# A change to a kernel

A Trainium2 kernel in raw Bass. Each change is traced through the code before it is run; then its result is given, and at the end why.

## The inputs

From the reference program:

~~~python
kernel_name = 'mk_prb_d1_jaxref_r4_4993da'
_drawn_inputs = setup_inputs
def setup_inputs(seed: int=0):
    np.random.seed(seed)
    _w = jnp.asarray
    def _L0_attn_setup():
        import jax, jax.numpy as jnp
        import numpy as np
        EMBED_DIM = 256
        NUM_HEADS = 16
        HEAD_DIM = EMBED_DIM // NUM_HEADS
        LN_EPS = 1e-05
        def _layernorm(x, g, b):
            mu = jnp.mean(x, axis=-1, keepdims=True)
            var = jnp.mean(jnp.square(x - mu), axis=-1, keepdims=True)
            return (x - mu) * jax.lax.rsqrt(var + LN_EPS) * g + b
        key = jax.random.key(seed)
        ks = jax.random.split(key, 5)
        N, L, C = (32, 577, EMBED_DIM)
        x = jax.random.normal(ks[0], (N, L, C), dtype=jnp.float32)
        ln1_g = jnp.ones((C,), dtype=jnp.float32)
        ln1_b = jnp.zeros((C,), dtype=jnp.float32)
        w_in = jax.random.normal(ks[1], (3 * C, C), dtype=jnp.float32) * C ** (-0.5)
        b_in = jax.random.normal(ks[2], (3 * C,), dtype=jnp.float32) * 0.02
        w_out = jax.random.normal(ks[3], (C, C), dtype=jnp.float32) * C ** (-0.5)
        b_out = jax.random.normal(ks[4], (C,), dtype=jnp.float32) * 0.02
        return {'x': x, 'ln1_g': ln1_g, 'ln1_b': ln1_b, 'w_in': w_in, 'b_in': b_in, 'w_out': w_out, 'b_out': b_out}
    _L0_attn_in = _L0_attn_setup()
    def _L0_ffn_setup():
        import jax, jax.numpy as jnp
        import numpy as np
        EMB = 256
        FF = 4 * EMB
        def _ternary(w):
            scale = jnp.maximum(jnp.mean(jnp.abs(w)), 1e-08)
            w_t = jnp.clip(jnp.round(w / scale), -1.0, 1.0)
            return w + jax.lax.stop_gradient(w_t - w)
        key = jax.random.key(seed)
        kx, k1, k2, kb1, kb2 = jax.random.split(key, 5)
        x = jax.random.normal(kx, (4, 512, EMB), dtype=jnp.float32)
        lim1 = 1.0 / np.sqrt(EMB)
        lim2 = 1.0 / np.sqrt(FF)
        W1 = jax.random.uniform(k1, (FF, EMB), jnp.float32, -lim1, lim1)
        b1 = jax.random.uniform(kb1, (FF,), jnp.float32, -lim1, lim1)
        W2 = jax.random.uniform(k2, (EMB, FF), jnp.float32, -lim2, lim2)
        b2 = jax.random.uniform(kb2, (EMB,), jnp.float32, -lim2, lim2)
        return {'x': x, 'W1': W1, 'b1': b1, 'W2': W2, 'b2': b2}
    _L0_ffn_in = _L0_ffn_setup()
    _d = {'L0_attn_x': _L0_attn_in['x'], 'L0_attn_ln1_g': _L0_attn_in['ln1_g'], 'L0_attn_ln1_b': _L0_attn_in['ln1_b'], 'L0_attn_w_in': _L0_attn_in['w_in'], 'L0_attn_b_in': _L0_attn_in['b_in'], 'L0_attn_w_out': _L0_attn_in['w_out'], 'L0_attn_b_out': _L0_attn_in['b_out'], 'L0_ffn_W1': _L0_ffn_in['W1'], 'L0_ffn_b1': _L0_ffn_in['b1'], 'L0_ffn_W2': _L0_ffn_in['W2'], 'L0_ffn_b2': _L0_ffn_in['b2']}
    _x0 = _d['L0_attn_x']
    _d['L0_attn_x'] = jax.random.normal(jax.random.fold_in(jax.random.key(seed), 1), (2, 2048, 256), dtype=_x0.dtype)
    del _x0
    return _d
def setup_inputs(seed=0):
    import zlib
    import numpy as np
    out = dict(_drawn_inputs(seed))
    spreads = {'L0_attn_ln1_g': (1.0, 0.6), 'L0_attn_ln1_b': (0.0, 0.8)}
    factors = {'L0_attn_w_in': 8.0,
     'L0_attn_b_in': 8.0,
     'L0_attn_w_out': 8.0,
     'L0_attn_b_out': 64.0,
     'L0_ffn_b1': 25.32,
     'L0_ffn_b2': 64.0}
    for name, (base, spread) in spreads.items():
        noise = np.random.default_rng([zlib.crc32(name.encode()), seed]).standard_normal(out[name].shape)
        drawn = base * np.exp(spread * noise) if base else spread * noise
        out[name] = jnp.asarray(drawn.astype(out[name].dtype))
    for name, factor in factors.items():
        out[name] = (out[name] * factor).astype(out[name].dtype)
    return out
~~~

## The kernel

This version passes the check below. Parts that the changes do not touch are left out, as marked.

~~~python
from contextlib import ExitStack
import concourse.bass as bass
from concourse import mybir
F32 = mybir.dt.float32
F16 = mybir.dt.float16
I32 = mybir.dt.int32
ALU = mybir.AluOpType
ACT = mybir.ActivationFunctionType
AX = mybir.AxisListType
ds = bass.ds
P = 128
EPS = 1e-5
BANK = 512
ROT = 3
ROWS = 48
KROWS = 50
TILE = 64
TOP = 2.0 ** 12
SHIFT = 2.0 ** 15
EXPONENT = 0x7F800000
XS = 256.0
HTOP = 2.0 ** 14
AHEAD = 2
STEPS = 4
WARM = 16
PERIOD = "BBAPBBAPBBAPBBAP"
def wait(eng, sem, value):
    if not isinstance(value, int) or value > 0:
        eng.wait_ge(sem, value)
def attention_ffn(nc, x, cols, rows, w_qv, w_o, w_1, w_2, ident, out):
    NB, L, C = x.shape
    FF = w_1.shape[1] // (C // P)
    D = 16
    H = C // D
    NH = NB * H
    KC = C // P
    KF = FF // P
    NBLK = L // P
    NCH = L // BANK
    TG = BANK // P
    NT = NB * L // P
    NG = NT // TG
    HC = P // D
    NPER = NBLK // 2
    NA = NBLK * (NCH // 2)
    NE = NBLK * NCH
    W = 2 * BANK
    HALF = BANK // 2
    SCALE = 1.0 / float(D) ** 0.5
# ... lines 50 to 52 left out
    q_dram = nc.dram_tensor("q_parts", (2, C, NB * L), F16, kind="Internal").ap()
    o_dram = nc.dram_tensor("o_heads", (NH, NCH, 2 * D, BANK), F32, kind="Internal").ap()
    r_dram = nc.dram_tensor("o_recip", (NH, NCH, BANK), F32, kind="Internal").ap()
    ctx = ExitStack()
    with ctx:
        def sb(name, shape, dt=F32):
            return ctx.enter_context(nc.sbuf_tensor(name, shape, dt))
        def sem(name):
            return ctx.enter_context(nc.semaphore(name))
# ... lines 62 to 84 left out
        nhalf = sb("nhalf", [P, 2])
        expo = sb("minus_half", [P, 2, TG])
        gabs = sb("g_abs", [P, KC])
        babs = sb("b_abs", [P, KC])
# ... lines 89 to 96 left out
        unsig = sb("sigma_inverse", [P, 1])
        esc = sb("exp_scale", [P, 1])
        hs = sb("hidden_scale", [P, 1])
        hu = sb("hidden_unscale", [P, 1])
        vsc = sb("v_scale", [P, 1])
        vun = sb("v_unscale", [P, 1])
        gq_col = sb("sigma_g", [P, KC])
        gv_col = sb("v_scale_g", [P, KC])
        bqe_col = sb("bq_with_b", [P, KC])
        sbq_col = sb("sigma_bq", [P, KC])
        bv2 = sb("scaled_bv", [P, 2, C])
        bv_abs = sb("bv_abs", [P, C])
        bq_abs = sb("bq_abs", [P, C])
        ready = sb("table_ready", [P, 1])
        bv_sum = sb("bv_with_b", [P, C])
        vbound_row = sb("v_bound_row", [P, C])
        obound = sb("out_bound", [P, 1])
        ofloor = sb("out_floor", [P, 1])
        oinv = sb("out_floor_inverse", [P, 1])
        osc = sb("wo_scale", [P, 1])
        yun = sb("y_unscale", [P, 1])
        xn = sb("xn", [P, TG, C])
        zn = sb("zn", [P, TG, C])
        stats = sb("stats", [P, TG, 6])
        mv = sb("mean_var", [P, TG, 2])
        carrier = sb("wait_carrier", [P, 1])
        veps = sb("var_eps", [P, 2, TG])
        rstd = sb("rstd", [P, 2, TG])
        x1 = sb("x1", [P, KC, BANK], F16)
        x2 = sb("x2", [P, KC, BANK], F16)
        z1 = sb("z1", [P, KC, BANK], F16)
        z2 = sb("z2", [P, KC, BANK], F16)
        scr = sb("weight_scratch", [P, 4, BANK])
        below_sb = sb("below_half", [P, 4, BANK])
        wl = sb("wo_last", [P, C + 1])
        r_last = sb("recip_last", [P, NBLK])
        qp = sb("q_split", [P, KC, 2, BANK], F16)
        hid = sb("hidden", [P, KF, BANK])
        below = below_sb[:, :, :].rearrange("p i n -> p (i n)")
        scratch = [scr[:, n, :].rearrange("p (k c) -> p k c", k=KC) for n in range(4)]
        absq, absv, wqs, wvs = scratch
        wos, abso = absq, absv
        hp = [w[:, :].bitcast(F16).rearrange("p (f n) -> p f n", f=KF) for w in (w1, w2)]
        resid = sb("resid", [P, NT, C])
        v_all = sb("v_all", [P, NT, C])
        key = [sb(f"key{i}", [P, L], F16) for i in range(ROT)]
        qry = [sb(f"qry{i}", [P, L], F16) for i in range(ROT)]
        vst = sb("v_ones", [P, NBLK, 2 * D])
        prob = [w1, w2]
        part_max = [sb(f"part_max{i}", [P, NBLK, 2]) for i in range(2)]
        neg_max = sb("neg_max", [P, NBLK])
        max_rest = sb("max_rest", [P, NBLK])
        unit = sb("shift_unit", [P, NBLK])
        max_split = sb("max_split", [P, 2, NBLK], F16)
        max_rows = sb("max_rows", [2 * NBLK, P], F16)
        o_sb = sb("o_evacuated", [P, BANK])
        def flat(t):
            return t[:, :, :].rearrange("p a b -> p (a b)")
        def f32(t, n):
            return flat(t).bitcast(F32)[:, n * BANK:(n + 1) * BANK]
        pieces = [(0, H), (H, H + HC), (H + HC, NH - 1)]
        spread = [t[:, :, :, :].rearrange("p a b c -> p (a b c)").bitcast(F32) for t in (wqp, wvp)] + [wq.rearrange("p k c -> p (k c)")]
        shapes = [((h1 - h0) * L // n, n) for (h0, h1), n in zip(pieces, (2 * P, P, P))]
        sums = [t[0:r, 0:n] for t, (r, n) in zip(spread, shapes)]
        rsum = [t[0:r, 2 * P:2 * P + n] for t, (r, n) in zip(spread, shapes)]
        NT0 = KC * NCH
        NTILE = NT0 + NCH
        HR = P - D
        o_tile = [below_sb[:, n, :] for n in range(4)]
        r_tile = [scr[:, n, :] for n in range(4)]
        o_rest = [flat(t)[0:HR, n * BANK:(n + 1) * BANK] for t in (xn, zn) for n in range(2)]
        r_rest = [f32(t, n)[0:HR, :] for t in (w1t, w2t) for n in range(2)]
        on = [hid[:, n, :].bitcast(F16).rearrange("p (s n) -> p s n", s=2) for n in range(NT0)] + [x1, x2, z1, z2]
        on_rest = [scr[0:HR, n, :].bitcast(F16).rearrange("p (s n) -> p s n", s=2) for n in range(NCH)]
        o_last = [qp[:, k, :, :].rearrange("p s n -> p (s n)").bitcast(F32) for k in range(2)]
        def o_parts(g, k):
            if g < NCH:
                return on[KC * g + k]
            return on_rest[g - NCH] if k else on[NT0 + g - NCH]
        ps = ctx.enter_context(nc.psum_tensor("ps", [P, 8 * BANK], F32))
        def bank(b, n=1):
            return ps[:, b * BANK:(b + n) * BANK]
# ... lines 179 to 190 left out
        py = [bank(2), bank(3)]
# ... lines 192 to 221 left out
        s_q = sem("q_psum")
        s_qa = sem("q_part1")
        s_q2 = sem("q_part2")
        s_qs = sem("q_stored")
        s_v = sem("v_psum")
        s_vd = sem("v_done")
        s_h = sem("hidden_psum")
        s_g = sem("gelu_done")
        s_h1 = sem("hidden_part1")
        s_h2 = sem("hidden_part2")
        s_f = sem("ffn_psum")
        s_ra = sem("resid_ffn_added")
        s_lh = sem("first_half_loaded")
        s_ld = [sem(f"head_loaded{i}") for i in range(ROT)]
        s_a = sem("pass_a")
        s_r = sem("row_max")
        s_m = sem("max_dve")
        s_mp = sem("max_split_pool")
        s_mt = sem("max_transposed")
        s_mc = sem("max_copied")
        s_mr = sem("max_rows_in_place")
        s_b = sem("pass_b")
        s_e = sem("exp_done")
        s_vs = sem("v_staged")
        s_pv = sem("pv_done")
        s_o = sem("o_evacuated")
        s_os = sem("o_stored")
        s_wl = sem("wo_last_loaded")
        s_wz = sem("wo_last_zeroed")
        s_oa = sem("wo_abs")
        s_ob = sem("out_bound_psum")
        s_od = sem("out_scale")
        s_ow = sem("wo_scaled")
        s_op = sem("wo_part2")
        s_sl = sem("sums_loaded")
        s_rc = sem("recip_done")
        s_rw = sem("recip_stored")
        s_ol = [sem(f"o_pair_loaded{i}") for i in range(2)]
        s_on = sem("o_normalised")
        s_kl = [sem(f"o_rest_loaded{j}") for j in range(NCH)]
        s_kp = sem("o_rest_parts")
        s_kn = sem("o_rest_normalised")
        s_y = sem("y_psum")
        s_yd = sem("y_added")
        s_yl = sem("y_last_psum")
        s_lr = sem("last_recip")
        s_ld2 = sem("y_last_added")
        s_out = sem("out_stored")
        BETWEEN = (0, 1, 3, 5)
        BETWEEN_LAST = (1, 2, 3, 4, 5, 6)
        ROWS_AT = (2, 1, 1, 0)
        ROWS_AT_LAST = (2, 2, 2, 0)
        EARLY = 6
        HALF_GROUPS = NG // NB // 2
        HALF_STEPS = NBLK // 2
        assert HALF_STEPS + len(BETWEEN) * (NG - 1 - NG // NB) + EARLY + len(BETWEEN_LAST) == NA
        assert HALF_STEPS == len(BETWEEN) * HALF_GROUPS
        def row_step(h, a):
            if h:
                return a // 2, a % 2
            if a < HALF_STEPS:
                return a, 0
            if a < 2 * HALF_STEPS:
                return a - HALF_STEPS, 1
            return a // 2, a % 2
        def tile(c):
            return TILE * (c % 2)
        def a_step(eng, h, v, a):
            pair = pa[a % 2]
            wait(eng, s_r, NA * h + a - 1)
            blk, side = row_step(h, a)
            for j in range(2):
                c = 2 * side + j
                r = tile(c)
                mm = eng.matmul(pair[:, j * BANK:(j + 1) * BANK], key[v][r:r + ROWS, blk * P:(blk + 1) * P],
                                qry[v][r:r + ROWS, c * BANK:(c + 1) * BANK], start=True, stop=True)
            mm.then_inc(s_a, 1)
        MAX_AT = 56
        EVAC_AT = 4
        TURNS = NE + 1
        assert ROT * TURNS % len(pb) == 0
        def ring_bank(k, i, last):
            return pb[(TURNS * k + i + (i >= MAX_AT and not last)) % len(pb)]
        def max_bank(k):
            return pb[(TURNS * ((k + ROT - 1) % ROT) + MAX_AT) % len(pb)][:, 0:P // 2].bitcast(F16)
        def max_transpose(eng, h, k):
            eng.wait_ge(s_mp, 2 * h + 2)
            wait(eng, s_e, NE * (h - 1) + MAX_AT - len(pb) + 1)
            eng.transpose(max_bank(k)[0:2 * NBLK, 0:P], max_split[:, :, :].rearrange("p s k -> p (s k)"), idh[:, :]).then_inc(s_mt, 1)
        def pv_half(eng, h, kb, x):
# ... lines 312 to 314 left out
            if x == 0 or whole:
# ... lines 316 to 318 left out
                if kb == 0:
                    wait(eng, s_o, h)
            c0, c1 = (0, BANK) if whole else (x * HALF, (x + 1) * HALF)
            for c in range(NCH):
                mm = eng.matmul(pv[32 * c:32 * c + 2 * D, c0:c1], vst[:, kb, :],
                                prob[kb % 2][:, c * BANK + c0:c * BANK + c1], start=(kb == 0), stop=(kb == NBLK - 1 and x == 1))
            if x:
                mm.then_inc(s_pv, 1)
        def b_chunk(eng, h, v, kb, c):
# ... lines 328 to 332 left out
            elif MAX_AT <= i < MAX_AT + len(pb) - 1:
                eng.wait_ge(s_e, NE * h + i - len(pb) + 2)
            else:
                wait(eng, s_e, NE * h + i - len(pb) + 1)
            r = tile(c)
            eng.matmul(ring_bank(v, i, False), key[v][r:r + KROWS, kb * P:(kb + 1) * P],
                       qry[v][r:r + KROWS, c * BANK:(c + 1) * BANK], start=True, stop=True).then_inc(s_b, 1)
        def pe_head(eng, j, k):
# ... lines 341 to 344 left out
            for q in range(NPER):
                steps = iter([(1 if q + AHEAD < NPER else 2, STEPS * ((q + AHEAD) % NPER) + n) for n in range(STEPS)])
                for what in PERIOD:
                    if what == "B":
# ... lines 349 to 352 left out
                    elif what == "P":
# ... lines 354 to 357 left out
                        kb, x = kb + x, 1 - x
                    else:
                        ahead, a = next(steps)
                        if left >= ahead:
# ... lines 362 to 364 left out
        def last_at(n):
            return [m for m in range(NBLK) if min(m // TG * TG + TG + 1 + m % TG, NBLK) == n]
        def last_chunk(eng, i):
            h, v = NH - 1, (NH - 1) % ROT
            kb, c = i % NBLK, i // NBLK
            if i == 0:
                eng.wait_ge(s_mr, 32 * (h + 1))
            eng.wait_ge(s_e, NE * h + i - len(pb) + 1)
            r = tile(i)
            eng.matmul(ring_bank(v, i, True), key[v][r:r + KROWS, kb * P:(kb + 1) * P],
                       qry[v][r:r + KROWS, c * BANK:(c + 1) * BANK], start=True, stop=True).then_inc(s_b, 1)
        def pv_block(eng, n):
            h, c, k0 = NH - 1, n // TG, n % TG * NCH
            eng.wait_ge(s_e, NE * h + NCH * (n + 1))
            if n == 0 or n == 2:
                eng.wait_ge(s_vs, 2 * h + 1 + n // 2)
            if k0 == 0:
                eng.wait_ge(s_o, h + max(0, c - 1))
            for j in range(NCH):
                mm = eng.matmul(pv_last[c % 2][32 * j:32 * j + 2 * D, :], vst[:, k0 + j, :],
                                prob[n % 2][:, j * BANK:(j + 1) * BANK], start=(k0 == 0), stop=(k0 == NBLK - NCH))
            mm.then_inc(s_pv, 1)
        def project(eng, n, j):
            g, t = n // 2, 2 * (n % 2) + j
            if j == 0:
                if n == 0:
                    eng.wait_ge(s_op, 1)
                if g < NCH:
                    eng.wait_ge(s_on, 3 * KC * (g + 1))
                else:
                    eng.wait_ge(s_on, 3 * (NT0 + g - NCH + 1))
                    eng.wait_ge(s_kn, g - NCH + 1)
                wait(eng, s_yd, n - 1)
            terms = [(k, a, b) for k in range(KC) for a, b in ((0, 0), (1, 0), (0, 1))]
            for m, (k, a, b) in enumerate(terms):
                rows = HR if g >= NCH and k else P
                mm = eng.matmul(py[n % 2][:, j * C:(j + 1) * C], o_parts(g, k)[0:rows, a, t * P:(t + 1) * P],
                                wop[0:rows, b, k, :], start=(m == 0), stop=(m == len(terms) - 1))
            if j:
                mm.then_inc(s_y, 1)
        def project_last(eng, m):
            c, t = m // TG, m % TG
            eng.wait_ge(s_o, NH + c)
            if m < 3 * TG:
                wait(eng, s_ld2, m)
            eng.matmul(pl[m][:, 0:C + 1], o_last[c % 2][:, t * P:(t + 1) * P], wl[:, :], start=True, stop=True).then_inc(s_yl, 1)
        def pe_last(eng):
            eng.wait_ge(s_r, NA * NH)
            eng.wait_ge(s_wl, 16 * 2 * NCH)
            for n in range(NBLK):
                for j in range(2):
                    last_chunk(eng, NCH * n + j)
                if n:
                    pv_block(eng, n - 1)
                else:
                    for x in range(2):
                        pv_half(eng, NH - 2, NBLK - 1, x)
                for j in range(2, NCH):
                    last_chunk(eng, NCH * n + j)
                for j in range(2):
                    project(eng, n, j)
                for m in last_at(n):
                    project_last(eng, m)
            pv_block(eng, NBLK - 1)
            for m in last_at(NBLK):
                project_last(eng, m)
        NPC = 4
        block = ctx.enter_context(nc.Block())
        @block.sync
        def _(sp):
            def load_x(g):
                sp.dma_start(resid[:, g * TG:(g + 1) * TG, :], x_v[g]).then_inc(s_x[g], 16)
            load_x(0)
            sp.dma_start(wqv[:, :, :, :].rearrange("p i k c -> p (i k c)"), w_qv).then_inc(s_wqv, 16)
            sp.dma_start(w2[:, :], w_2).then_inc(s_w[1], 16)
            load_x(1)
            sp.dma_start(wo[:, :, :].rearrange("p k c -> p (k c)"), w_o).then_inc(s_wo, 16)
            for g in range(2, NG):
                load_x(g)
            sp.wait_ge(s_pc, NPC)
            pads = [(k, r) for k in key for r in (ROWS, TILE + ROWS)]
            for k, r in pads[1:]:
                sp.dma_start(k[r:r + 2, :], key[0][ROWS:KROWS, :]).then_inc(s_pad, 16)
            sp.wait_ge(s_wz, 1)
            sp.wait_ge(s_sg, 8)
            for j in range(NCH):
                sp.dma_start(wl[32 * j:32 * j + D, 0:C], w_o[P - D:P, (KC - 1) * C:KC * C]).then_inc(s_wl, 16)
                sp.dma_start(wl[32 * j + D:32 * j + D + 1, C:C + 1], vsc[0:1, 0:1]).then_inc(s_wl, 16)
            def store_q(g):
                sp.wait_ge(s_q2, KC * (g + 1))
                for k in range(KC):
                    sp.dma_start(q_dram[:, k * P:(k + 1) * P, g * BANK:(g + 1) * BANK].rearrange("s p n -> p s n"),
                                 qp[:, k, :, :]).then_inc(s_qs, 16)
            def load_columns(h, v, c0, n, s):
                b, hh = h // H, h % H
                src = q_dram[:, ds(hh * D, D), ds(b * L + c0, n)]
                k, q = key[v][:, c0:c0 + n], qry[v][:, c0:c0 + n]
                for r in (0, TILE):
                    sp.dma_start(k[r:r + 2 * D, :], src).then_inc(s, 16)
                    sp.dma_start(k[r + 2 * D:r + 3 * D, :], src[0]).then_inc(s, 16)
                    sp.dma_start(q[r:r + 2 * D, :], src[0:1].to_broadcast((2, D, n))).then_inc(s, 16)
                    sp.dma_start(q[r + 2 * D:r + 3 * D, :], src[1]).then_inc(s, 16)
            def load_head(h, v):
                load_columns(h, v, 0, L, s_ld[v])
            def max_rows_in(h, v):
                sp.wait_ge(s_mc, h + 1)
                for r in (0, TILE):
                    sp.dma_start(qry[v][r + ROWS:r + KROWS, :].rearrange("s (k p) -> s k p", p=P), max_rows[:, :]).then_inc(s_mr, 16)
            def store_o(h):
                sp.wait_ge(s_o, h + 1)
                sp.dma_start(o_dram[h].rearrange("c r n -> (c r) n"), o_sb[:, :]).then_inc(s_os, 16)
            sp.wait_ge(s_pad, 16 * (2 * ROT - 1))
            for g in range(HALF_GROUPS):
                store_q(g)
            sp.wait_ge(s_qs, 16 * KC * HALF_GROUPS)
            load_columns(0, 0, 0, L // 2, s_lh)
            for g in range(HALF_GROUPS, NG // NB):
                store_q(g)
            sp.wait_ge(s_qs, 16 * KC * NG // NB)
            load_columns(0, 0, L // 2, L // 2, s_ld[0])
            for h in range(1, ROT):
                load_head(h, h)
            for g in range(NG // NB, NG):
                store_q(g)
            sp.wait_ge(s_qs, 16 * KC * NG)
            max_rows_in(0, 0)
            max_rows_in(1, 1)
            def sums_in(n):
                h0, h1 = pieces[n]
                sp.wait_ge(s_os, 16 * h1)
                sp.dma_start(sums[n], o_dram[h0:h1, :, D, :].rearrange("h c n -> (h c) n")).then_inc(s_sl, 16)
            def recip_out(n):
                h0, h1 = pieces[n]
                sp.wait_ge(s_rc, n + 1)
                sp.dma_start(r_dram[h0:h1].rearrange("h c n -> (h c) n"), rsum[n]).then_inc(s_rw, 16)
            def load_pair(j):
                sp.wait_ge(s_rw, 16 if KC * j < NT0 else 32)
                wait(sp, s_on, 3 * 2 * (j - 1))
                for n in range(2 * j, 2 * j + 2):
                    h0, c = (n % KC * HC, n // KC) if n < NT0 else (H, n - NT0)
                    sp.dma_start(o_tile[n % 4], o_dram[h0:h0 + HC, c, 0:D, :]).then_inc(s_ol[j % 2], 16)
                    sp.dma_start(r_tile[n % 4],
                                 r_dram[h0:h0 + HC, c:c + 1, :].to_broadcast((HC, D, BANK))).then_inc(s_ol[j % 2], 16)
            def load_rest(j, t, src):
                sp.dma_start(t, src).then_inc(s_kl[j], 16)
            PIECE_AT = {H + 1: 0, H + HC + 1: 1}
            PAIR_AT = {H + 4 + j: j for j in range(NT0 // 2)}
            PAIR_AT.update({H + HC + 4 + j: NT0 // 2 + j for j in range((NTILE - NT0) // 2)})
            for h in range(1, NH):
                if h + 2 < NH:
                    sp.wait_ge(s_b, NE * h)
                    load_head(h + 2, (h + 2) % ROT)
                store_o(h - 1)
                if h + 1 < NH:
                    max_rows_in(h + 1, (h + 1) % ROT)
                if h in PIECE_AT:
                    sums_in(PIECE_AT[h])
                if h - 2 in PIECE_AT:
                    recip_out(PIECE_AT[h - 2])
                if h in PAIR_AT:
                    load_pair(PAIR_AT[h])
            sums_in(2)
            recip_out(2)
            h0 = H + HC
            for j in range(NCH):
                load_rest(j, o_rest[j], o_dram[h0:NH - 1, j, 0:D, :])
                if j == 0:
                    sp.wait_ge(s_rw, 16 * 3)
                load_rest(j, r_rest[j], r_dram[h0:NH - 1, j:j + 1, :].to_broadcast((NH - 1 - h0, D, BANK)))
            for g in range(NG):
                rows = [(0, TG)] if g + 1 < NG else [(t, t + 1) for t in range(TG)]
                sp.wait_ge(s_yd, 2 * (g + 1))
                for t0, t1 in rows:
                    wait(sp, s_ld2, TG * (g - NCH) + t1 if g >= NCH else 0)
                    sp.dma_start(out_v[g][:, t0:t1, :], resid[:, g * TG + t0:g * TG + t1, :]).then_inc(s_out, 16)
            sp.wait_ge(s_out, 16 * (NG - 1 + TG))
        @block.gpsimd
        def _(pool):
            sets = [(expo[:, :, :], -0.5), (vst[:, :, :], 1.0), (unit[:, :], 1.0 / SHIFT),
                    (key[0][TILE // 2:TILE, :], SHIFT)]
            for n, (dst, value) in enumerate(sets):
                pool.memset(dst, value).then_inc(s_pc, 1)
                pool.wait_ge(s_pc, n + 1)
            pool.memset(wl[:, :], 0.0).then_inc(s_wz, 1)
            def rsqrt(g):
                pool.wait_ge(s_ln, 4 * g + 3)
                pool.tensor_tensor(rstd[:, :, :], veps[:, :, :], expo[:, :, :], ALU.pow).then_inc(s_rs, 1)
            rsqrt(0)
            pool.wait_ge(s_row, 16)
            pool.tensor_tensor(bias_row[:, :], bo_row, b2_row, ALU.add).then_inc(s_row, 1)
            for g in range(1, NG):
                rsqrt(g)
            def add_bias(g):
                pool.wait_ge(s_ra, 2 * (g + 1))
                for t in range(g * TG, (g + 1) * TG):
                    last = pool.tensor_tensor(resid[:, t, :], resid[:, t, :], bias_row[:, :], ALU.add)
                last.then_inc(s_xb, 1)
            def stage(h, n):
                b, hh = h // H, h % H
                k0 = n * NBLK // 2
                pool.tensor_copy(vst[:, k0:k0 + NBLK // 2, 0:D],
                                 v_all[:, ds(b * NBLK + k0, NBLK // 2), ds(hh * D, D)]).then_inc(s_vs, 1)
            def split_max(h):
                pool.wait_ge(s_m, h + 1)
                wait(pool, s_mt, h)
                pool.tensor_tensor(max_split[:, 0, :], neg_max[:, :], unit[:, :], ALU.mult)
                pool.tensor_tensor(max_rest[:, :], neg_max[:, :], unit[:, :], ALU.mult).then_inc(s_mp, 1)
                pool.wait_ge(s_mp, 2 * h + 1)
                pool.tensor_tensor(max_split[:, 1, :], max_rest[:, :], max_split[:, 0, :], ALU.subtract).then_inc(s_mp, 1)
            pool.wait_ge(s_vd, 2 * NG // NB)
            stage(0, 0)
            stage(0, 1)
            split_max(0)
            pool.wait_ge(s_row, 17)
            for g in range(NG):
                add_bias(g)
            pool.wait_ge(s_vd, 2 * NG)
            def normalise(j):
                pool.wait_ge(s_ol[j % 2], 64 * (j // 2 + 1))
                for n in range(2 * j, 2 * j + 2):
                    o = o_tile[n % 4]
                    pool.tensor_tensor(o, o, r_tile[n % 4], ALU.mult).then_inc(s_on, 1)
                    pool.wait_ge(s_on, 3 * n + 1)
                    pool.tensor_copy(on[n][:, 0, :], o).then_inc(s_on, 1)
                    pool.wait_ge(s_on, 3 * n + 2)
                    pool.tensor_tensor(on[n][:, 1, :], o, on[n][:, 0, :], ALU.subtract).then_inc(s_on, 1)
            PAIR_AT = {H + 5 + j: j for j in range(NT0 // 2)}
            PAIR_AT.update({H + HC + 5 + j: NT0 // 2 + j for j in range((NTILE - NT0) // 2)})
            for h in range(1, NH):
                pool.wait_ge(s_pv, NBLK * h - NBLK // 2)
                stage(h, 0)
                split_max(h)
                pool.wait_ge(s_pv, NBLK * h)
                stage(h, 1)
                if h in PAIR_AT:
                    normalise(PAIR_AT[h])
        @block.vector
        def _(dve):
            dve.memset(ones[:, :], 1.0).then_inc(s_c, 1)
            def ternary(j, src, dst):
                n = 4 * j
                dve.wait_ge(s_wp, j + 1)
                dve.tensor_scalar(thr[:, j:j + 1], total[j], 1.0 / (FF * C), 1e-8,
                                  ALU.mult, ALU.max).then_inc(s_wd, 1)
                dve.wait_ge(s_wd, n + 1)
                dve.tensor_scalar(half[:, j:j + 1], thr[:, j:j + 1], 0.5, None, ALU.mult)
                dve.tensor_scalar(nhalf[:, j:j + 1], thr[:, j:j + 1], -0.5, None, ALU.mult).then_inc(s_wd, 1)
                dve.wait_ge(s_wd, n + 2)
                dve.tensor_scalar(below, src[:, :], nhalf[:, j:j + 1], None, ALU.is_lt).then_inc(s_wd, 1)
                dve.wait_ge(s_wd, n + 3)
                dve.scalar_tensor_tensor(out=dst[:, :, :].rearrange("p k n -> p (k n)"), in0=src[:, :],
                                         scalar=half[:, j:j + 1], in1=below, op0=ALU.is_gt,
                                         op1=ALU.subtract).then_inc(s_wd, 1)
            def stats_of(g):
                x = resid[:, g * TG:(g + 1) * TG, :]
                dve.wait_ge(s_x[g], 16)
                for t in range(TG):
                    last = dve.bn_stats(stats[:, t, :], x[:, t, :])
                last.then_inc(s_ln, 1)
                dve.wait_ge(s_ln, 4 * g + 1)
                dve.memset(carrier[:, :], 0.0)
                for t in range(TG):
                    last = dve.bn_aggr(mv[:, t, :], stats[:, t, :])
                last.then_inc(s_ln, 1)
                dve.wait_ge(s_ln, 4 * g + 2)
                wait(dve, s_rs, g)
                dve.tensor_scalar(veps[:, 0, :], mv[:, :, 1], EPS, None, ALU.add)
                dve.tensor_scalar(veps[:, 1, :], mv[:, :, 1], 1.0 + EPS, EPS * EPS, ALU.mult, ALU.add).then_inc(s_ln, 1)
            def norm(g):
                x = resid[:, g * TG:(g + 1) * TG, :]
                wait(dve, s_tr, g)
                dve.wait_ge(s_rs, g + 1)
                for n, dst in enumerate((xn, zn)):
                    for t in range(TG):
                        last = dve.tensor_scalar(dst[:, t, :], x[:, t, :], mv[:, t, 0:1], rstd[:, n, t:t + 1],
                                                 ALU.subtract, ALU.mult)
                last.then_inc(s_ln, 1)
            def second_parts(g):
                dve.wait_ge(s_tr, g + 1)
                if g == 0:
                    z_parts(g)
                for k in range(KC):
                    dve.wait_ge(s_x1, KC * g + k + 1)
                    dve.scalar_tensor_tensor(out=x2[:, k, :], in0=tr_x[k], scalar=XS, in1=x1[:, k, :],
                                             op0=ALU.mult, op1=ALU.subtract).then_inc(s_x2, 1)
                if g:
                    z_parts(g)
            def z_parts(g):
                for k in range(KC):
                    dve.wait_ge(s_z1, KC * g + k + 1)
                    dve.tensor_tensor(z2[:, k, :], tr_z[k], z1[:, k, :], ALU.subtract).then_inc(s_z, 1)
            def q_split(g):
                wait(dve, s_qs, 16 * KC * g)
                for k in range(KC):
                    dve.wait_ge(s_qa, KC * g + k + 1)
                    dve.scalar_tensor_tensor(out=qp[:, k, 1, :], in0=pq[k], scalar=sbq_col[:, k:k + 1], in1=qp[:, k, 0, :],
                                             op0=ALU.add, op1=ALU.subtract).then_inc(s_q2, 1)
            def value(g, j):
                dve.wait_ge(s_v, 2 * g + j + 1)
                dve.tensor_tensor(v_all[:, g * TG + 2 * j:g * TG + 2 * j + 2, :],
                                  pq[j].rearrange("p (t c) -> p t c", c=C), bv2[:, :, :], ALU.add).then_inc(s_vd, 1)
            def add_ffn(g, j):
                r = resid[:, g * TG + 2 * j:g * TG + 2 * j + 2, :]
                dve.wait_ge(s_f, 2 * g + j + 1)
                dve.scalar_tensor_tensor(out=r, in0=pf[j].rearrange("p (t c) -> p t c", c=C), scalar=hu[:, 0:1], in1=r,
                                         op0=ALU.mult, op1=ALU.add).then_inc(s_ra, 1)
            def reach_of_q():
                dve.wait_ge(s_abs, 1)
                dve.tensor_tensor(reach[:, :], gabs[:, :], babs[:, :], ALU.add).then_inc(s_sg, 1)
                dve.wait_ge(s_sg, 1)
                for k in range(KC):
                    dve.tensor_scalar(b_rep[:, k, :], ones[:, :], b_col[:, k:k + 1], None, ALU.mult)
                    last = dve.tensor_scalar(reach_rep[:, k, :], ones[:, :], reach[:, k:k + 1], None, ALU.mult)
                last.then_inc(s_sg, 1)
            def sigma():
# ... lines 680 to 694 left out
                dve.wait_ge(s_sg, 6)
                dve.reciprocal(inv2[:, :], floor2[:, :])
                dve.tensor_scalar(hu[:, :], floor2[:, 1:2], 1.0 / HTOP, None, ALU.mult)
                dve.tensor_scalar(vun[:, :], floor2[:, 2:3], 1.0 / HTOP, None, ALU.mult)
# ... lines 699 to 710 left out
            def out_scale():
# ... lines 712 to 718 left out
                dve.wait_ge(s_od, 3)
                dve.reciprocal(oinv[:, :], ofloor[:, :])
                dve.tensor_scalar(yun[:, :], ofloor[:, :], vun[:, 0:1], 1.0 / HTOP, ALU.mult, ALU.mult).then_inc(s_od, 1)
                dve.wait_ge(s_od, 4)
                dve.tensor_scalar(osc[:, :], oinv[:, :], HTOP, None, ALU.mult).then_inc(s_od, 1)
            def results(g, rows=None):
                for i in range(KF // 2):
                    if rows:
                        rows((ROWS_AT_LAST if g == NG - 1 else ROWS_AT)[i])
                    if i == KF // 2 - 1:
                        if g == NG - 1:
# ... lines 730 to 737 left out
            def max_step(h, a):
                if a == 0:
                    wait(dve, s_m, h - 1)
                dve.wait_ge(s_a, NA * h + a + 1)
                blk, side = row_step(h, a)
                dve.tensor_reduce(part_max[h % 2][:, blk, side:side + 1], pa[a % 2], AX.X, ALU.max).then_inc(s_r, 1)
            def split_max(h):
                dve.wait_ge(s_r, NA * (h + 1))
                wait(dve, s_mp, 2 * h)
                dve.tensor_reduce(neg_max[:, :], part_max[h % 2][:, :, :], AX.X, ALU.max, negate=True).then_inc(s_m, 1)
# ... lines 748 to 758 left out
            q_split(0)
            norm(1)
            dve.wait_ge(s_id, 16)
            dve.tensor_copy(idh[:, :], idf[:, :]).then_inc(s_idh, 1)
            ternary(1, w2, w2t)
            out_scale()
            results(0)
            steps = iter([(0, a) for a in range(NA)] + [(1, a) for a in range(STEPS * AHEAD)])
            def first_rows(n):
                for _ in range(n):
                    max_step(*next(steps))
            for g in range(1, NG - 1):
                second_parts(g)
                stats_of(g + 1)
                value(g - 1, 1)
                if g == 1:
                    dve.wait_ge(s_ow, KC + 1)
                    dve.tensor_tensor(wop[:, 1, :, :], wos, wop[:, 0, :, :], ALU.subtract).then_inc(s_op, 1)
                norm(g + 1)
                for j in range(2):
                    add_ffn(g - 1, j)
                q_split(g)
                results(g, first_rows if g >= HALF_GROUPS else None)
            g = NG - 1
            second_parts(g)
            value(g - 1, 1)
            add_ffn(g - 1, 0)
            first_rows(EARLY)
            add_ffn(g - 1, 1)
            q_split(g)
            results(g, first_rows)
            value(g, 1)
            first_rows(STEPS * AHEAD // 2)
            add_ffn(g, 0)
            first_rows(STEPS * AHEAD // 2)
            add_ffn(g, 1)
            def recip(n):
                dve.wait_ge(s_sl, 16 * (n + 1))
                dve.reciprocal(rsum[n], sums[n]).then_inc(s_rc, 1)
            for h in range(1, NH):
                for a in range(STEPS * AHEAD if h == 1 else 0, NA):
                    max_step(h, a)
                    if a == 0:
                        split_max(h - 1)
                if h in (H + 3, H + HC + 3):
                    recip(0 if h < H + HC else 1)
            split_max(NH - 1)
            def add_y(n, lasts):
                r = resid[:, 2 * n:2 * n + 2, :]
                dve.wait_ge(s_y, n + 1)
                dve.wait_ge(s_xb, n // 2 + 1)
                wait(dve, s_ld2, lasts)
                dve.scalar_tensor_tensor(out=r, in0=py[n % 2].rearrange("p (t c) -> p t c", c=C), scalar=yun[:, 0:1], in1=r,
                                         op0=ALU.mult, op1=ALU.add).then_inc(s_yd, 1)
            def normalise_rest(j):
                o = o_rest[j]
                dve.wait_ge(s_kl[j], 32)
                dve.wait_ge(s_on, 3 * NTILE)
                dve.tensor_tensor(o, o, r_rest[j], ALU.mult).then_inc(s_kp, 1)
                dve.wait_ge(s_kp, 2 * j + 1)
                dve.tensor_copy(on_rest[j][:, 0, :], o).then_inc(s_kp, 1)
                dve.wait_ge(s_kp, 2 * j + 2)
                dve.tensor_tensor(on_rest[j][:, 1, :], o, on_rest[j][:, 0, :], ALU.subtract).then_inc(s_kn, 1)
            def add_last(m, adds):
                dve.wait_ge(s_yl, m + 1)
                dve.reciprocal(r_last[:, m:m + 1], pl[m][:, C:C + 1]).then_inc(s_lr, 1)
                dve.wait_ge(s_lr, m + 1)
                dve.wait_ge(s_yd, adds)
                r = resid[:, NT // NB + m, :]
                dve.scalar_tensor_tensor(out=r, in0=pl[m][:, 0:C], scalar=r_last[:, m:m + 1], in1=r,
                                         op0=ALU.mult, op1=ALU.add).then_inc(s_ld2, 1)
            lasts = 0
            for n in range(NBLK):
                add_y(n, lasts)
                if n == 0:
                    recip(2)
                if NCH <= n < 2 * NCH:
                    normalise_rest(n - NCH)
                for m in last_at(n):
                    add_last(m, n + 1)
                    lasts += 1
            for m in last_at(NBLK):
                add_last(m, NBLK)
        @block.scalar
        def _(act):
            act.dma_start(idf[:, :], ident).then_inc(s_id, 16)
            act.dma_start(col[:, :], cols).then_inc(s_col, 16)
            act.dma_start(w1[:, :], w_1).then_inc(s_w[0], 16)
            act.dma_start(row[:, :, :].rearrange("p n c -> p (n c)"), rows.to_broadcast((P, 4 * C))).then_inc(s_row, 16)
            act.wait_ge(s_c, 1)
            act.activation(ready[:, :], ones[:, 0:1], ACT.Gelu)
            def abs_sum(j, w):
                act.wait_ge(s_w[j], 16)
                act.activation(hid[:, KF // 2 * j:KF // 2 * (j + 1), :].rearrange("p f n -> p (f n)"), w[:, :], ACT.Abs,
                               accum_out=wabs[:, j:j + 1]).then_inc(s_wa, 1)
            act.wait_ge(s_col, 16)
            act.activation(gabs[:, :], g_col, ACT.Abs, scale=float(C) ** 0.5)
            act.activation(babs[:, :], b_col, ACT.Abs)
            act.activation(b1abs[:, 0:KF], b1_col, ACT.Abs, accum_out=b1abs[:, KF:KF + 1]).then_inc(s_abs, 1)
            act.wait_ge(s_wqv, 16)
            act.activation(absq, wq, ACT.Abs)
            act.activation(absv, wv, ACT.Abs).then_inc(s_abs, 1)
            act.wait_ge(s_row, 16)
            act.activation(bv_abs[:, :], bv_row, ACT.Abs)
            act.activation(bq_abs[:, :], bq_row, ACT.Abs).then_inc(s_abs, 1)
            abs_sum(0, w1)
            def scaled(w, col, out, part, s):
                for k in range(KC):
                    act.activation(out[:, k, :], w[:, k, :], ACT.Identity, scale=col[:, k:k + 1]).then_inc(s, 1)
                act.wait_ge(s, KC)
                act.activation(part[:, 0, :, :], out, ACT.Copy).then_inc(s, 1)
            def group(g, first):
                act.wait_ge(s_tr, g + 1)
# ... lines 872 to 877 left out
                if first:
# ... lines 879 to 883 left out
                    act.activation(abso, wo[:, :, :], ACT.Abs).then_inc(s_oa, 1)
                else:
                    if g == 1:
                        act.wait_ge(s_od, 5)
# ... lines 888 to 909 left out
            def evacuate(h):
                act.wait_ge(s_pv, NBLK * (h + 1))
                wait(act, s_os, 16 * h)
                act.activation(o_sb[:, :], pv, ACT.Copy).then_inc(s_o, 1)
            def copy_max(h, k):
                act.wait_ge(s_mt, h + 1)
                wait(act, s_mr, 32 * h)
                act.activation(max_rows[:, :], max_bank(k)[0:2 * NBLK, 0:P], ACT.Copy).then_inc(s_mc, 1)
            def evacuate_last(c):
                act.wait_ge(s_pv, NBLK * (NH - 1) + TG * (c + 1))
                wait(act, s_yl, TG * (c - 1))
                act.activation(o_last[c % 2], pv_last[c % 2], ACT.Copy).then_inc(s_o, 1)
# ... lines 922 to 943 left out
        def _(pe):
            def ffn_down(g, t, between=None):
                for f in range(KF):
                    for i in range(2):
                        mm = pe.matmul(pf[t // 2][:, (t % 2) * C:(t % 2 + 1) * C], hp[i][:, f, t * P:(t + 1) * P],
                                       w2t[:, f, :], start=(f == 0 and i == 0), stop=(f == KF - 1 and i == 1))
                    if f == KF - 1 and t % 2:
                        mm.then_inc(s_f, 1)
                    if between and f % 2:
                        between()
            def abs_total(j):
                pe.wait_ge(s_wa, j + 1)
                pe.matmul(total[j], ones[:, :], wabs[:, j:j + 1], start=True, stop=True).then_inc(s_wp, 1)
            def part_products(out, rows, cols, n):
                terms = [(k, i, j) for k in range(KC) for i, j in ((0, 0), (0, 1), (1, 0))]
                for m, (k, i, j) in enumerate(terms):
                    mm = pe.matmul(out, rows(k, i, j), cols(k, i, j), start=(m == 0), stop=(m == len(terms) - 1))
                return mm
            zp = (z1, z2)
            def values(g, j):
                if g == 0:
                    pe.wait_ge(s_wvp, 1)
                pe.wait_ge(s_q2, KC * g + j + 1)
                for t in range(2 * j, 2 * j + 2):
                    mm = part_products(pq[j][:, (t % 2) * C:(t % 2 + 1) * C],
                                       lambda k, i, n: zp[n][:, k, t * P:(t + 1) * P],
                                       lambda k, i, n: wvp[:, i, k, :], C)
                mm.then_inc(s_v, 1)
            def step_count(g):
                return len(BETWEEN) * (min(max(0, g - HALF_GROUPS), HALF_GROUPS) + max(0, g - NG // NB))
            def group(g, between=None, between_down=None):
# ... lines 975 to 987 left out
                if first:
                    abs_total(0)
                    pe.wait_ge(s_wqp, 1)
                    pe.wait_ge(s_sg, 9)
                else:
                    values(g - 1, 1)
                    pe.wait_ge(s_h2, KF // 2 * g)
                    for t in range(TG):
                        ffn_down(g - 1, t, between_down if t >= TG // 2 else None)
                wait(pe, s_vd, 2 * g)
                pe.wait_ge(s_z, KC * (g + 1))
# ... lines 999 to 1005 left out
                for f in range(KF):
                    if f < 2:
                        wait(pe, s_ra, 2 * (g - 1) + f + 1)
                    else:
                        pe.wait_ge(s_g, KF * g + f - 1)
                    for k in range(KC):
                        for i, part in enumerate((x1, x2)):
                            mm = pe.matmul(pf[f % 2], w1t[:, k, f * P:(f + 1) * P], part[:, k, :],
                                           start=(k == 0 and i == 0), stop=(k == KC - 1 and i == 1))
                    mm.then_inc(s_h, 1)
# ... lines 1016 to 1021 left out
                    if f == 3:
                        values(g, 0)
                    if between and f in (BETWEEN_LAST if g == NG - 1 else BETWEEN):
                        between()
            pe.wait_ge(s_c, 1)
# ... lines 1027 to 1040 left out
            def first_a():
                h, a = next(steps, (None, None))
                if h is None:
                    return
                if h == 0 and a == 0:
                    pe.wait_ge(s_lh, 128)
                elif a == (HALF_STEPS if h == 0 else 0):
                    pe.wait_ge(s_ld[h], 128)
                a_step(pe, h, h, a)
            def first_a_early(calls=iter(range(TG * KF // 4))):
                n = next(calls)
                if n == 0:
                    pe.wait_ge(s_z, KC * NG)
                    pe.wait_ge(s_x2, KC * NG)
                if n < EARLY:
                    first_a()
            for g in range(1, NG - 1):
                if g == NG // NB:
                    pe.wait_ge(s_pad, 16 * (2 * ROT - 1))
                group(g, first_a if g >= HALF_GROUPS else None)
            group(NG - 1, first_a, first_a_early)
            values(NG - 1, 1)
            pe.wait_ge(s_h2, KF // 2 * NG)
            def second_a(calls=iter(range(TG * KF // 2))):
                if next(calls) % 2 == 0:
                    first_a()
# ... lines 1067 to 1077 left out
def kernel(L0_attn_x, L0_attn_ln1_g, L0_attn_ln1_b, L0_attn_w_in, L0_attn_b_in, L0_attn_w_out, L0_attn_b_out,
# ... lines 1079 to 1083 left out
    def array(a):
        return np.ascontiguousarray(np.asarray(a))
    def columns(v):
        return array(np.asarray(v).reshape(-1, P).T)
    w_in, b_in = np.asarray(L0_attn_w_in), np.asarray(L0_attn_b_in)
    def by_rows(w):
        return array(np.asarray(w).T.reshape(-1, P, w.shape[0]).transpose(1, 0, 2).reshape(P, -1))
# ... lines 1091 to 1099 left out
    args = [nc.dram_tensor(f"in_{n}", a.shape, mybir.dt.from_np(a.dtype), kind="ExternalInput").ap()
            for n, a in arrays.items()]
    out = nc.dram_tensor("out", tuple(L0_attn_x.shape), F32, kind="ExternalOutput").ap()
# ... lines 1103 to 1106 left out
~~~

## The check

Each version is built for the chip and then run in the instruction-level simulator with its race detector on. The run must end, and the outputs must be finite and agree with the reference within bounds. A version can fail by a data race, a semaphore race, a deadlock, NaN or inf, wrong values, a read of memory that it has not written, or a refusal by the build. The simulator fills memory that was never written with NaN and refuses most reads of bytes that still belong to an earlier tile.

## Change 1, to the kernel above

~~~diff
--- before.py
+++ after.py
@@ -130,6 +130,7 @@
         below_sb = sb("below_half", [P, 4, BANK])
         wl = sb("wo_last", [P, C + 1])
         r_last = sb("recip_last", [P, NBLK])
+        minus = sb("minus_one", [P, P // 2])
         qp = sb("q_split", [P, KC, 2, BANK], F16)
         hid = sb("hidden", [P, KF, BANK])
         below = below_sb[:, :, :].rearrange("p i n -> p (i n)")
@@ -255,6 +256,7 @@
         s_op = sem("wo_part2")
         s_sl = sem("sums_loaded")
         s_rc = sem("recip_done")
+        s_rp = sem("recip_pool")
         s_rw = sem("recip_stored")
         s_ol = [sem(f"o_pair_loaded{i}") for i in range(2)]
         s_on = sem("o_normalised")
@@ -428,7 +430,13 @@
             pv_block(eng, NBLK - 1)
             for m in last_at(NBLK):
                 project_last(eng, m)
-        NPC = 4
+        NPC = 5
+        RECIP_PARTS = [4, 2]
+        RECIP_AT = {H + 2 + n: (0, n) for n in range(4)}
+        RECIP_AT.update({H + HC + 2 + n: (1, n) for n in range(2)})
+        PIECE_OUT = {H + 6: 0, H + HC + 4: 1}
+        PAIR_IN = {H + 7 + j: j for j in range(NT0 // 2)}
+        PAIR_IN.update({H + HC + 4 + j: NT0 // 2 + j for j in range((NTILE - NT0) // 2)})
         block = ctx.enter_context(nc.Block())
         @block.sync
         def _(sp):
@@ -495,7 +503,7 @@
                 sp.dma_start(sums[n], o_dram[h0:h1, :, D, :].rearrange("h c n -> (h c) n")).then_inc(s_sl, 16)
             def recip_out(n):
                 h0, h1 = pieces[n]
-                sp.wait_ge(s_rc, n + 1)
+                sp.wait_ge(s_rc if n == 2 else s_rp, 1 if n == 2 else sum(RECIP_PARTS[:n + 1]))
                 sp.dma_start(r_dram[h0:h1].rearrange("h c n -> (h c) n"), rsum[n]).then_inc(s_rw, 16)
             def load_pair(j):
                 sp.wait_ge(s_rw, 16 if KC * j < NT0 else 32)
@@ -508,8 +516,6 @@
             def load_rest(j, t, src):
                 sp.dma_start(t, src).then_inc(s_kl[j], 16)
             PIECE_AT = {H + 1: 0, H + HC + 1: 1}
-            PAIR_AT = {H + 4 + j: j for j in range(NT0 // 2)}
-            PAIR_AT.update({H + HC + 4 + j: NT0 // 2 + j for j in range((NTILE - NT0) // 2)})
             for h in range(1, NH):
                 if h + 2 < NH:
                     sp.wait_ge(s_b, NE * h)
@@ -519,10 +525,10 @@
                     max_rows_in(h + 1, (h + 1) % ROT)
                 if h in PIECE_AT:
                     sums_in(PIECE_AT[h])
-                if h - 2 in PIECE_AT:
-                    recip_out(PIECE_AT[h - 2])
-                if h in PAIR_AT:
-                    load_pair(PAIR_AT[h])
+                if h in PIECE_OUT:
+                    recip_out(PIECE_OUT[h])
+                if h in PAIR_IN:
+                    load_pair(PAIR_IN[h])
             sums_in(2)
             recip_out(2)
             h0 = H + HC
@@ -540,7 +546,7 @@
             sp.wait_ge(s_out, 16 * (NG - 1 + TG))
         @block.gpsimd
         def _(pool):
-            sets = [(expo[:, :, :], -0.5), (vst[:, :, :], 1.0), (unit[:, :], 1.0 / SHIFT),
+            sets = [(minus[:, :], -1.0), (expo[:, :, :], -0.5), (vst[:, :, :], 1.0), (unit[:, :], 1.0 / SHIFT),
                     (key[0][TILE // 2:TILE, :], SHIFT)]
             for n, (dst, value) in enumerate(sets):
                 pool.memset(dst, value).then_inc(s_pc, 1)
@@ -588,16 +594,21 @@
                     pool.tensor_copy(on[n][:, 0, :], o).then_inc(s_on, 1)
                     pool.wait_ge(s_on, 3 * n + 2)
                     pool.tensor_tensor(on[n][:, 1, :], o, on[n][:, 0, :], ALU.subtract).then_inc(s_on, 1)
-            PAIR_AT = {H + 5 + j: j for j in range(NT0 // 2)}
-            PAIR_AT.update({H + HC + 5 + j: NT0 // 2 + j for j in range((NTILE - NT0) // 2)})
+            def recip(n, part):
+                c0 = part * P // 2
+                pool.wait_ge(s_sl, 16 * (n + 1))
+                pool.tensor_tensor(rsum[n][:, c0:c0 + P // 2], sums[n][:, c0:c0 + P // 2], minus[0:shapes[n][0], :],
+                                   ALU.pow).then_inc(s_rp, 1)
             for h in range(1, NH):
                 pool.wait_ge(s_pv, NBLK * h - NBLK // 2)
                 stage(h, 0)
                 split_max(h)
                 pool.wait_ge(s_pv, NBLK * h)
                 stage(h, 1)
-                if h in PAIR_AT:
-                    normalise(PAIR_AT[h])
+                if h in RECIP_AT:
+                    recip(*RECIP_AT[h])
+                if h - 1 in PAIR_IN:
+                    normalise(PAIR_IN[h - 1])
         @block.vector
         def _(dve):
             dve.memset(ones[:, :], 1.0).then_inc(s_c, 1)
@@ -792,16 +803,11 @@
             add_ffn(g, 0)
             first_rows(STEPS * AHEAD // 2)
             add_ffn(g, 1)
-            def recip(n):
-                dve.wait_ge(s_sl, 16 * (n + 1))
-                dve.reciprocal(rsum[n], sums[n]).then_inc(s_rc, 1)
             for h in range(1, NH):
                 for a in range(STEPS * AHEAD if h == 1 else 0, NA):
                     max_step(h, a)
                     if a == 0:
                         split_max(h - 1)
-                if h in (H + 3, H + HC + 3):
-                    recip(0 if h < H + HC else 1)
             split_max(NH - 1)
             def add_y(n, lasts):
                 r = resid[:, 2 * n:2 * n + 2, :]
@@ -831,7 +837,8 @@
             for n in range(NBLK):
                 add_y(n, lasts)
                 if n == 0:
-                    recip(2)
+                    dve.wait_ge(s_sl, 16 * 3)
+                    dve.reciprocal(rsum[2], sums[2]).then_inc(s_rc, 1)
                 if NCH <= n < 2 * NCH:
                     normalise_rest(n - NCH)
                 for m in last_at(n):
~~~

### Trace

1. The diff in order.
   - Adds SBUF `minus` [128, 64] F32, 256 bytes per partition.
   - Adds semaphore `s_rp`.
   - `NPC` 4→5. New tables `RECIP_PARTS`, `RECIP_AT`, `PIECE_OUT`, `PAIR_IN`.
   - `recip_out` waits on `s_rp` for pieces 0 and 1, and on `s_rc` ≥ 1 for piece 2.
   - sync: stores of reciprocals and loads of pairs move to other heads.
   - gpsimd: one more memset, first in `sets`; a new `recip(n, part)` with `ALU.pow`; `normalise` moves.
   - vector: pieces 0 and 1 leave; piece 2 is written inline at `n == 0`.

2. Constants: NB=2, L=2048, C=256, H=16, NH=32, HC=8, NBLK=16, NCH=4, KC=2, NT0=8, NTILE=12, NG=8. `pieces` = (0,16), (16,24), (24,31). `shapes` = (128,256), (128,128), (112,128). The tables give `RECIP_AT` 18..21 → (0,0..3) and 26, 27 → (1,0..1); `PIECE_OUT` 22 → 0 and 28 → 1; `PAIR_IN` 23..26 → 0..3 and 28, 29 → 4, 5. No key in any one table collides. All of them, and `h - 1` for gpsimd (24..27, 29, 30), lie in 1..31.

3. Do the parts cover each piece? `c0 = part * P // 2` gives 0, 64, 128, 192 for piece 0, so 256 columns, and 0, 64 for piece 1, so 128 columns. All of `rsum[0]` and `rsum[1]` is written. Shapes are [128,64] for output, both inputs and `minus[0:128, :]`. Covered.

4. Is the operation legal and right? All three operands are F32 in SBUF, none in PSUM, which the Trainium skill's GPSIMD page forbids. The same engine already runs `tensor_tensor(rstd, veps, expo, ALU.pow)`, so tensor-tensor pow has a printed use in the kernel. `sums[n]` holds softmax denominators: sums of exponentials, positive, the same values `reciprocal` took. x to the power -1 is finite there, and an error of a few ulp is harmless.

5. Who writes `minus` first? `sets` entry 0, memset then `pool.wait_ge(s_pc, 1)`; further waits run to 5. The first use is at h = 18, after that wait. The sync stream waits `s_pc` ≥ `NPC` = 5 and then copies from `key[0]`; the key memset is now the fifth, so the wait includes it. With `NPC` left at 4 it would have missed it. Waits on `s_pc` in omitted lines cannot be seen; no printed one uses a literal.

6. Input of `recip(0, part)`. sync at h = 17 calls `sums_in(0)`: `s_os` ≥ 256. `evacuate(16)` waits `s_os` ≥ 256 before it writes `o_sb`, and `store_o(16)` waits on that evacuation, so no later store can fill the count. The load adds 16 to `s_sl`; gpsimd waits `s_sl` ≥ 16 at each part. `sums_in(1)` is at h = 25, after `recip_out(0)` at 22 waited for all four parts, each behind `s_sl` ≥ 16. Piece 1 waits 32. `sums_in(2)` follows `recip_out(1)`, which waited `s_rp` ≥ 6, so 48 for the vector engine is also unambiguous.

7. Output. `recip_out(0)` waits `sum([4])` = 4; only four increments can exist before h = 26 on gpsimd. Could a part of piece 1 fill in for one of piece 0? `recip(1,0)` needs `s_sl` ≥ 32, issued after `recip_out(0)` passed. `recip_out(1)` waits 6, the total of all parts. Piece 2 waits `s_rc` ≥ 1, and the inline vector reciprocal is now the sole increment. Each closes.

8. Pair loads. `load_pair(0)` at 23 waits `s_rw` ≥ 16, with the store issued at 22. At 28 `recip_out(1)` stands before `load_pair(4)` in the same trip, and the load waits `s_rw` ≥ 32, so r_dram is written first. This stalls the queue for one DMA only. Final loads wait 48.

9. Tile reuse. `load_pair(j)` waits `s_on` ≥ 6(j-1). Pair 2 at sync 25 needs 6, produced by gpsimd `normalise(0)` at 24. Pair 3 at 26 needs 12, from 25. Pair 4 at 28 needs 18, from 26. Pair 5 at 29 needs 24, from 27. `s_ol[j % 2]` reaches 64 per pair, and pair j+2 is issued after pair j was consumed. Each slot is free when loaded.

10. Can sync and gpsimd lock each other? gpsimd at 18 waits for sync's h = 17 work. Before `sums_in(0)` sync needs `s_b` ≥ 1088, `s_o` ≥ 17 and `s_mc` ≥ 19; the last comes from gpsimd `split_max(18)`, which precedes `recip(0,0)` in the same trip. At 26 the same holds: sync 25 needs `s_mc` ≥ 27, and `split_max(26)` precedes `recip(1,0)`. Then sync 22 needs parts through gpsimd 21, and its own `max_rows_in(23)` already needed `split_max(23)`. Sync 28 needs part (1,1) from gpsimd 27, while its `max_rows_in(29)` has already needed `split_max(29)`. gpsimd 24 needs pair 0 from sync 23, whose preceding `max_rows_in(24)` uses `split_max(24)`, already issued. No cycle.

11. Storage under the results: `rsum[0]`, `rsum[1]` lie over `wqp` and `wvp` at F32 columns 256 up, `sums` below 256; they do not overlap. Their projection readers ran on PE before the heads; gpsimd's `s_pv` waits at h ≥ 18 follow those on the PE. The Trainium skill's TensorE page says matmuls complete in program order, which supports this.

12. Did the removed vector waits guard something else? sync formerly learnt of vector progress through `s_rc` before writing `below_sb` and `scr`. It still does through `s_mc` ← `s_mt` ← `s_mp` ← `s_m`, whose vector increment comes after the ternary and weight-part work. ACT use of `scr` is ordered by `s_o`. `normalise_rest` keeps `s_kl` and `s_on` ≥ 36. The inline reciprocal waits 48 itself, then `s_rc` orders the store. Nothing dangles.

13. End of run: `project` for g = 6, 7 needs `s_on` 33 and 36; gpsimd 29 and 30 produce tiles 8..11, reaching 36. Every pair is normalised exactly once. Growth of 256 bytes per partition is small.

14. Weighing: no fault found. The riskiest new access is the sync read of `rsum[0]` written in four gpsimd pieces; `sum(RECIP_PARTS[:n + 1])` closes it, with `s_sl` ≥ 32 keeping piece 1 out. The residual risk is an unseen literal wait on `s_pc`. The forecast is a pass.

Verdict before the run: it passes the check (chance of passing: 92 in 100).

### Result

The version passed the check. It also gave the right result on a Trainium2 chip.

## Why change 1 passed

A near version deadlocked:

~~~text
DeadlockException: Deadlock detected!
simulate(): machine quiescent with 19 timeline(s) still parked — deadlock:
  core 0 I-17237: parked on SemWait { wait: SyncWait { sync_type: semaphore, id: 156, ant_name: Some("max_split_pool"), wait_mode: sem_ge_imm, wait_value: Some(38), wait_reg: None }, receive_overhead_ns: 12 }
  core 0 I-2922: parked on SemWait { wait: SyncWait { sync_type: semaphore, id: 153, ant_name: Some("pass_a"), wait_mode: sem_ge_imm, wait_value: Some(613), wait_reg: None }, receive_overhead_ns: 7 }
[cut]
~~~

From that version to this one:

~~~diff
--- before.py
+++ after.py
@@ -433,8 +433,8 @@
         NPC = 5
         RECIP_PARTS = [4, 2]
-        RECIP_AT = {H + 1 + n: (0, n) for n in range(4)}
-        RECIP_AT.update({H + HC + 1 + n: (1, n) for n in range(2)})
-        PIECE_OUT = {H + 5: 0, H + HC + 3: 1}
-        PAIR_IN = {H + 6 + j: j for j in range(NT0 // 2)}
+        RECIP_AT = {H + 2 + n: (0, n) for n in range(4)}
+        RECIP_AT.update({H + HC + 2 + n: (1, n) for n in range(2)})
+        PIECE_OUT = {H + 6: 0, H + HC + 4: 1}
+        PAIR_IN = {H + 7 + j: j for j in range(NT0 // 2)}
         PAIR_IN.update({H + HC + 4 + j: NT0 // 2 + j for j in range((NTILE - NT0) // 2)})
         block = ctx.enter_context(nc.Block())
~~~

The place most easily broken is where gpsimd's `recip(0, 0)` waits for a load that sync issues late in its trip. In sync trip 17, `max_rows_in(18, ...)` stands before `sums_in(0)` and waits `s_mc` ≥ 19. That count comes from `copy_max` for head 18, behind `s_mt` ≥ 19, behind `max_transpose`'s `eng.wait_ge(s_mp, 2 * h + 2)`, which is 38. Only gpsimd's `split_max(18)`, in trip 18, brings `s_mp` to 38.

The near version had `RECIP_AT = {H + 1 + n: (0, n) ...}`, so gpsimd waited `s_sl` ≥ 16 at the end of trip 17, before trip 18's `split_max(18)`. That closes the cycle: load, `s_mc`, `s_mt`, `s_mp`, gpsimd, load. The printed part of the message shows one edge of it: I-17237 is parked on `max_split_pool` at 38; the gpsimd and sync waits are not among the printed lines and follow from the code. The `pass_a` wait at 613 is 32·19 + 4 + 1, `max_step(19, 4)`, likely the vector engine starved behind the halted PE.

`H + 2 + n` puts the first part in trip 18, after `split_max(18)`. `H + HC + 2 + n` does the same for piece 1: sync trip 25 needs `s_mc` ≥ 27, and `split_max(26)` precedes `recip(1, 0)`. The old second entry, at 25, had the same cycle, which the run never reached. The rule comes from the code: each queue blocks in program order at its waits. The printed wait at 38 agrees with it.

The trace in hindsight. The forecast was right. Step 10 decided it: it followed sync's `s_mc` ≥ 19 to `split_max(18)` and placed that before `recip(0,0)` in trip 18, the very order the near version broke. Step 11 rests partly on left-out lines: the q projection's readers and the buffers behind `spread` are not printed. Step 4's error of "a few ulp" for pow is a guess; the passing values settle that it is accurate enough here. Step 14's doubt about an unseen literal wait on `s_pc` did no harm in the run. The chip run gave the right result as well.

To carry over. When work that waits on a DMA moves to another engine's queue, list every wait the issuing queue meets before that DMA, and check that none depends on an instruction placed later in the queue that now waits. Here one head's difference in `RECIP_AT` decides between a pass and a deadlock.
